# A change to a kernel

A Trainium2 kernel in raw Bass. Each change is traced through the code before it is run; then its result is given, and at the end why.

## The inputs

From the reference program:

~~~python
kernel_name = 'mk_sandwich_d1_jaxref_r8_64f40e'
~~~

The reference program's inputs, by name, type and shape:

~~~text
L0_attn_x: float32 [32, 256, 128]
L0_attn_Wq: float32 [128, 128]
L0_attn_bq: float32 [128]
L0_attn_Wk: float32 [128, 128]
L0_attn_bk: float32 [128]
L0_attn_Wv: float32 [128, 128]
L0_attn_bv: float32 [128]
L0_attn_Wo: float32 [128, 128]
L0_attn_bo: float32 [128]
L0_ffn_gamma_x: float32 [128]
L0_ffn_gamma_slot: float32 [128]
L0_ffn_slot_embeds: float32 [8, 64, 128]
L0_ffn_w1: float32 [128, 512]
L0_ffn_w2: float32 [512, 128]
~~~

## The kernel

This version passes the check below.

~~~python
import concourse.bass as bass
from concourse import mybir
from contextlib import ExitStack
def attention_and_slot_mixture(
    nc: bass.Bass,
    x: bass.AP, wq: bass.AP, bq: bass.AP, wk: bass.AP, bk: bass.AP, wv: bass.AP, bv: bass.AP,
    wo: bass.AP, bo: bass.AP, gamma_x: bass.AP, gamma_slot: bass.AP, slot_embeds: bass.AP,
    w1: bass.AP, w2: bass.AP, out: bass.AP,
):
    F32 = mybir.dt.float32
    F32R = mybir.dt.float32r
    ALU = mybir.AluOpType
    ACT = mybir.ActivationFunctionType
    AX = mybir.AxisListType
    NB, SEQ, DIM = x.shape
    P = 128
    NC = SEQ // P
    NH = 16
    HD = DIM // NH
    NE, NT, _ = slot_embeds.shape
    SLOTS = NE * NT
    SJ = SLOTS // P
    HID = w1.shape[1]
    FJ = HID // P
    KVF = NH * HD * HD
    FEAT = KVF + DIM
    HALF = KVF // 2
    HH = NH // 2
    QKV = 3 * DIM
    XW = DIM + 2
    NM = SJ + NC
    EPS_LN = 1e-5
    EPS_RMS = 1e-12
    ROOT_DIM = float(DIM) ** 0.5
    x_v = x.rearrange("b (c p) d -> b p c d", p=P)
    out_v = out.rearrange("b (c p) d -> b p c d", p=P)
    ctx = ExitStack()
    with ctx:
        def sb(name, shape, dt=F32):
            return ctx.enter_context(nc.sbuf_tensor(name, shape, dt))
        def pb(name, shape, dt=F32):
            return ctx.enter_context(nc.psum_tensor(name, shape, dt))
        def sem(name):
            return ctx.enter_context(nc.semaphore(name))
        ident = sb("ident", [P, P])
        tri_f = sb("tri_f", [P, P])
        tri = sb("tri", [P, P], F32R)
        ones_r = sb("ones_r", [P, P], F32R)
        ones_f = sb("ones_f", [1, P])
        blockmask = sb("blockmask", [2 * NM, NM])
        minus_half = sb("minus_half", [P, SJ])
        plus_half = sb("plus_half", [P, SJ])
        w_in = sb("w_in", [P, 4, DIM])
        b_row = sb("b_row", [1, 4 * DIM])
        bias = sb("bias", [P, 4 * DIM])
        wqkv_hi = sb("wqkv_hi", [P, QKV], F32R)
        wqkv_lo = sb("wqkv_lo", [P, QKV], F32R)
        wo_t = sb("wo_t", [P, DIM])
        gx_col = sb("gx_col", [P, 1])
        gs_col = sb("gs_col", [P, 1])
        se_in = sb("se_in", [P, SJ, DIM])
        se_sq = sb("se_sq", [P, SJ, DIM])
        se_norm = sb("se_norm", [P, SJ])
        se_f = sb("se_f", [P, SLOTS])
        se_hi = sb("se_hi", [P, SLOTS], F32R)
        se_lo = sb("se_lo", [P, SLOTS], F32R)
        w1_in = sb("w1_in", [P, HID])
        w1_hi = sb("w1_hi", [P, HID], F32R)
        w1_lo = sb("w1_lo", [P, HID], F32R)
        w2_in = sb("w2_in", [P, FJ, DIM])
        X = [sb(f"X{u}", [P, NC, DIM]) for u in range(2)]
        xh = sb("xh", [P, NC, DIM])
        xT_hi = sb("xT_hi", [P, SEQ], F32R)
        xT_lo = sb("xT_lo", [P, SEQ], F32R)
        qkv = sb("qkv", [P, NC, QKV])
        Q = [sb(f"Q{u}", [P, NC, DIM]) for u in range(2)]
        kv = sb("kv", [P, NC, FEAT])
        kv_hi = sb("kv_hi", [P, NC, FEAT], F32R)
        kv_lo = sb("kv_lo", [P, NC, FEAT], F32R)
        x_res = [sb(f"x_res{u}", [P, NC, DIM]) for u in range(2)]
        prod = sb("prod", [P, NC, FEAT])
        numden = sb("numden", [P, NC, DIM + NH])
        den_inv = sb("den_inv", [P, NC, NH])
        att = sb("att", [P, NC, DIM])
        attT = sb("attT", [P, SEQ])
        y = sb("y", [P, NC, DIM])
        x1 = [sb(f"x1_{u}", [P, NC, DIM]) for u in range(2)]
        x1_res = [sb(f"x1_res{u}", [P, NC, DIM]) for u in range(2)]
        xn = [sb(f"xn{u}", [P, NC, XW]) for u in range(2)]
        xnT_hi = sb("xnT_hi", [P, SEQ], F32R)
        xnT_lo = sb("xnT_lo", [P, SEQ], F32R)
        maxima = sb("maxima", [P, NM])
        neg_max = sb("neg_max", [P, 2 * NM], F32R)
        max_rows = sb("max_rows", [2 * NM, NM, P], F32R)
        disp = sb("disp", [P, NC, SLOTS])
        comb = [sb(f"comb{u}", [P, SJ, SEQ]) for u in range(2)]
        disp_inv = sb("disp_inv", [P, SJ])
        slots = sb("slots", [P, SJ, DIM])
        slT_hi = sb("slT_hi", [P, SLOTS], F32R)
        slT_lo = sb("slT_lo", [P, SLOTS], F32R)
        hid = sb("hid", [P, FJ, SLOTS])
        proc = sb("proc", [P, SJ, XW])
        comb_inv = sb("comb_inv", [P, NC])
        mix = sb("mix", [P, NC, DIM])
        mixh = sb("mixh", [P, NC, DIM])
        res = [sb(f"res{u}", [P, NC, DIM]) for u in range(2)]
        def stats_set(name):
            return (sb(name + "_st", [P, NC, 6]), sb(name + "_mv", [P, NC, 2]), sb(name + "_ve", [P, NC]),
                    sb(name + "_rs", [P, NC]))
        st_x, st_y, st_1, st_o = (stats_set("ln_" + n) for n in ("x", "y", "x1", "mix"))
        root_v = sb("root_v", [P, NC])
        rms_n = sb("rms_n", [P, NC])
        rms_inv = sb("rms_inv", [P, NC])
        rms_n2 = sb("rms_n2", [P, NC])
        scale_n = sb("scale_n", [P, NC])
        WB = pb("WB", [P, 2, 512])
        LA = pb("LA", [P, 2, 512])
        LB = pb("LB", [P, 2, 512])
        HB = pb("HB", [P, 2, 512])
        LBv = LB[:, :, :].rearrange("p g (j t) -> p (g j) t", t=SEQ)
        SL = LA[:, :, 0:2 * XW].rearrange("p g (j d) -> p g j d", d=XW)
        OB = HB[:, 1, 0:NC * XW].rearrange("p (c d) -> p c d", d=XW)
        PR = HB[:, 0, :].rearrange("p (j d) -> p j d", d=DIM)
        s_const = sem("s_const")
        s_wload = sem("s_wload")
        s_seload = sem("s_seload")
        s_pe0 = sem("s_pe0")
        s_sesum = sem("s_sesum")
        s_senorm = sem("s_senorm")
        s_dve0 = sem("s_dve0")
        s_setup = sem("s_setup")
        s_dve0s = sem("s_dve0s")
        x_loaded = [sem(f"x_loaded{u}") for u in range(2)]
        x_res_loaded = [sem(f"x_res_loaded{u}") for u in range(2)]
        x_stats, x_var, x_rstd, xh_ready, xT_done = (sem("s_" + n) for n in ("xst", "xve", "xrs", "xh", "xT"))
        xT_hi_ready, xT_lo_ready = sem("s_xThi"), sem("s_xTlo")
        qkv_done = [sem(f"s_qkv{c}") for c in range(NC)]
        biased = [sem(f"s_biased{c}") for c in range(NC)]
        q_ready, k_ready = sem("s_q"), sem("s_k")
        kv_built = sem("s_kv")
        kv_hi_ready = [sem(f"s_kvhi{c}") for c in range(NC)]
        kv_lo_ready = [sem(f"s_kvlo{c}") for c in range(NC)]
        UN = 2 * NC + 1
        cum_done = [sem(f"s_cum{k}") for k in range(UN)]
        prod_ready = [sem(f"s_prod{k}") for k in range(UN)]
        summed, den_ready, att_ready, att_T, attT_ready = (
            sem("s_" + n) for n in ("summed", "deninv", "att", "attTp", "attT"))
        wo_done, y_ready, y_stats, y_var, y_rstd, yh_ready, x1_ready = (
            sem("s_" + n) for n in ("wo", "y", "yst", "yve", "yrs", "yh", "x1"))
        x1_stats, x1_var, x1_rms, x1_inv, xn_ready, x1_saved = (
            sem("s_" + n) for n in ("x1st", "x1ve", "x1rms", "x1inv", "xn", "x1save"))
        x1_recip = sem("s_x1recip")
        x1_square, x1_root, x1_norm, x1_scale = (sem("s_x1" + n) for n in ("sq", "root", "norm", "scale"))
        xnT_done, xnT_hi_ready, xnT_lo_ready = sem("s_xnT"), sem("s_xnThi"), sem("s_xnTlo")
        la_done, lb_done, max_ready, neg_hi, neg_ready, maxT_done, rows_ready = (
            sem("s_" + n) for n in ("la", "lb", "max", "neghi", "neg", "maxT", "rows"))
        la_shifted, lb_shifted, disp_ready, comb_ready = (sem("s_" + n) for n in ("las", "lbs", "disp", "comb"))
        slots_done, slots_inv, slots_ready, slT_done, slT_hi_ready, slT_lo_ready = (
            sem("s_" + n) for n in ("sl", "slinv", "slots", "slT", "slThi", "slTlo"))
        hid_done = [sem(f"s_hid{f}") for f in range(FJ)]
        gelu_ready = [sem(f"s_gelu{f}") for f in range(FJ)]
        mix_done = [sem(f"s_mixdone{c}") for c in range(NC)]
        proc_done, proc_ready, mix_inv, mix_ready, mix_stats, mix_var, mix_rstd, mixh_ready, res_ready = (
            sem("s_" + n) for n in ("proc", "procs", "mixinv", "mixs", "mixst", "mixve", "mixrs", "mixh", "res"))
        stored = [sem(f"stored{u}") for u in range(2)]
        def after(eng, s, n):
            if not isinstance(n, int) or 0 <= n < NB:
                eng.wait_ge(s, n + 1)
        def after_apart(eng, s, n):
            value = n + 1 if isinstance(n, int) else eng.to_reg(n + 1)
            eng.wait_ge(s_const, 8)
            eng.wait_ge(s, value)
        def loaded(eng, s, n, u):
            eng.wait_ge(s[u], 16 * (n // 2 + 1) if isinstance(n, int) else 8 * (n - u + 2))
        STAGES = 5
        LOOP_FROM, LOOP_TO = 4, NB - STAGES - 1
        def pipeline(eng, step):
            def short(s):
                step(*[(s + k, (s + k) % 2) if 0 <= s + k < NB else None for k in range(STAGES)])
            for s in range(1 - STAGES, LOOP_FROM):
                short(s)
            with eng.Fori(LOOP_FROM // 2, LOOP_TO // 2) as m:
                for j in range(2):
                    step(*[(2 * m + (j + k), (j + k) % 2) for k in range(STAGES)])
            for s in range(LOOP_TO, NB):
                short(s)
        block = ctx.enter_context(nc.Block())
        @block.sync
        def _(sp):
            for i, w in enumerate((wq, wk, wv, wo)):
                sp.dma_start(w_in[:, i, :], w).then_inc(s_wload, 16)
            for i, b in enumerate((bq, bk, bv, bo)):
                sp.dma_start(b_row[0:1, i * DIM:(i + 1) * DIM], b.rearrange("(a n) -> a n", a=1)).then_inc(s_wload, 16)
            for u in range(2):
                sp.dma_start(X[u][:, :, :], x_v[u]).then_inc(x_loaded[u], 16)
            sp.dma_start(gx_col[:, :], gamma_x.rearrange("(p a) -> p a", a=1)).then_inc(s_seload, 16)
            sp.dma_start(gs_col[:, :], gamma_slot.rearrange("(p a) -> p a", a=1)).then_inc(s_seload, 16)
            se_v = slot_embeds.rearrange("e t d -> (e t) d").rearrange("(j p) d -> p j d", p=P)
            sp.dma_start(se_in[:, :, :], se_v).then_inc(s_seload, 16)
            sp.dma_start(w1_in[:, :], w1).then_inc(s_seload, 16)
            sp.dma_start(w2_in[:, :, :], w2.rearrange("(j p) d -> p j d", p=P)).then_inc(s_seload, 16)
            def row_of(view, n):
                if isinstance(n, int):
                    return view[n]
                return view[bass.ds(n, 1)].rearrange("b p c d -> p (b c) d")
            def store(n, u):
                after(sp, res_ready, n)
                sp.dma_start(row_of(out_v, n), res[u][:, :, :]).then_inc(stored[u], 16)
            def step(b, l, r, t, p):
                if p and not (isinstance(p[0], int) and p[0] + 2 >= NB):
                    n, u = p
                    after(sp, xh_ready, n)
                    sp.dma_start(X[u][:, :, :], row_of(x_v, n + 2)).then_inc(x_loaded[u], 16)
                if t:
                    n, u = t
                    after(sp, x1_ready, n - 2)
                    sp.dma_start(x_res[u][:, :, :], row_of(x_v, n)).then_inc(x_res_loaded[u], 16)
                if b and not (isinstance(b[0], int) and b[0] == 0):
                    store(b[0] - 1, 1 - b[1])
            pipeline(sp, step)
            store(NB - 1, (NB - 1) % 2)
            sp.wait_ge(stored[0], 16 * (NB // 2))
            sp.wait_ge(stored[1], 16 * (NB // 2))
        @block.gpsimd
        def _(pool):
            pool.memset(ident[:, :], 0.0).then_inc(s_const, 1)
            pool.memset(tri_f[:, :], 1.0).then_inc(s_const, 1)
            pool.memset(blockmask[:, :], 0.0).then_inc(s_const, 1)
            pool.memset(ones_r[:, :].bitcast(F32), 1.0)
            pool.memset(ones_f[:, :], 1.0)
            pool.memset(minus_half[:, :], -0.5)
            pool.memset(plus_half[:, :], 0.5)
            for u in range(2):
                pool.memset(xn[u][:, :, DIM:XW], 1.0)
            pool.memset(proc[:, :, DIM:XW], 1.0).then_inc(s_const, 1)
            pool.wait_ge(s_const, 4)
            pool.affine_select(out=ident[:, :], in_=ident[:, :], compare_op=ALU.not_equal, fill=1.0, base=0,
                               pattern=[[-1, P]], channel_multiplier=1).then_inc(s_const, 1)
            pool.affine_select(out=tri_f[:, :], in_=tri_f[:, :], compare_op=ALU.is_ge, fill=0.0, base=0,
                               pattern=[[1, P]], channel_multiplier=-1).then_inc(s_const, 1)
            pool.affine_select(out=blockmask[:, :], in_=blockmask[:, :], compare_op=ALU.not_equal, fill=1.0, base=0,
                               pattern=[[-1, NM]], channel_multiplier=1).then_inc(s_const, 1)
            pool.wait_ge(s_const, 7)
            pool.affine_select(out=blockmask[:, :], in_=blockmask[:, :], compare_op=ALU.not_equal, fill=1.0, base=-NM,
                               pattern=[[-1, NM]], channel_multiplier=1).then_inc(s_const, 1)
            pool.wait_ge(s_sesum, 1)
            pool.tensor_tensor(se_norm[:, :], se_norm[:, :], plus_half[:, :], ALU.pow).then_inc(s_senorm, 1)
            pool.wait_ge(s_senorm, 1)
            pool.tensor_scalar(se_norm[:, :], se_norm[:, :], EPS_RMS, 1.0, ALU.max, ALU.mult).then_inc(s_senorm, 1)
            def rstd(stats_done, var_done, rstd_done, st, n):
                _, mv, ve, rs = st
                after_apart(pool, stats_done, n)
                pool.tensor_scalar(ve[:, :], mv[:, :, 1], EPS_LN, 1.0, ALU.add, ALU.mult).then_inc(var_done, 1)
                after(pool, var_done, n)
                pool.tensor_tensor(rs[:, :], ve[:, :], minus_half[:, 0:NC], ALU.pow).then_inc(rstd_done, 1)
            def step(b, l, r, t, p):
                if t:
                    n, u = t
                    after(pool, kv_built, n)
                    after(pool, k_ready, n)
                    after(pool, cum_done[UN - 1], n - 1)
                    for c in range(NC):
                        after(pool, kv_hi_ready[c], n)
                        pool.tensor_tensor(kv_lo[:, c, :], kv[:, c, :], kv_hi[:, c, :].bitcast(F32), ALU.subtract)\
                            .then_inc(kv_lo_ready[c], 1)
                if l:
                    n, u = l
                    after_apart(pool, x1_ready, n)
                    after(pool, res_ready, n - 2)
                    pool.tensor_copy(x1_res[u][:, :, :], x1[u][:, :, :]).then_inc(x1_saved, 1)
                if r:
                    rstd(y_stats, y_var, y_rstd, st_y, r[0])
                if p:
                    n, u = p
                    after(pool, k_ready, n)
                    after(pool, biased[NC - 1], n)
                    after(pool, kv_hi_ready[NC - 1], n - 1)
                    after(pool, kv_lo_ready[NC - 1], n - 1)
                    for c in range(NC):
                        k_b = kv[:, c, KVF:FEAT].rearrange("p (h o e) -> p h o e", h=NH, o=1)\
                            .broadcast_to((P, NH, HD, HD))
                        v_b = qkv[:, c, 2 * DIM:QKV].rearrange("p (h d o) -> p h d o", h=NH, o=1)\
                            .broadcast_to((P, NH, HD, HD))
                        last = pool.tensor_tensor(kv[:, c, 0:KVF].rearrange("p (h d e) -> p h d e", h=NH, d=HD),
                                                  k_b, v_b, ALU.mult)
                    last.then_inc(kv_built, 1)
                if r:
                    n, u = r
                    rstd(x1_stats, x1_var, x1_rms, st_1, n)
                    mv, rs = st_1[1], st_1[3]
                    pool.tensor_scalar(root_v[:, :], mv[:, :, 1], float(DIM), 0.0, ALU.mult, ALU.add)\
                        .then_inc(x1_square, 1)
                    after(pool, x1_square, n)
                    pool.tensor_tensor(root_v[:, :], root_v[:, :], plus_half[:, 0:NC], ALU.pow).then_inc(x1_root, 1)
                    after(pool, x1_rms, n)
                    after(pool, x1_root, n)
                    after(pool, x1_inv, n - 1)
                    pool.tensor_tensor(rms_n[:, :], root_v[:, :], rs[:, :], ALU.mult).then_inc(x1_norm, 1)
                if p and not (isinstance(p[0], int) and p[0] + 1 >= NB):
                    rstd(x_stats, x_var, x_rstd, st_x, p[0] + 1)
                if b:
                    rstd(mix_stats, mix_var, mix_rstd, st_o, b[0])
            rstd(x_stats, x_var, x_rstd, st_x, 0)
            pipeline(pool, step)
        @block.scalar
        def _(act):
            def copy(dst, src):
                return act.activation(dst, src, ACT.Copy)
            def step(b, l, r, t, p):
                if b:
                    n, u = b
                    for f in range(FJ):
                        after(act, hid_done[f], n)
                        if f == 0:
                            after(act, proc_done, n - 1)
                        act.activation(hid[:, f, :], HB[:, f % 2, :], ACT.Gelu).then_inc(gelu_ready[f], 1)
                if p:
                    n, u = p
                    after(act, xT_done, n)
                    after(act, qkv_done[NC - 1], n - 1)
                    copy(xT_hi[:, :], WB[:, 1, 0:SEQ]).then_inc(xT_hi_ready, 1)
                if r:
                    n, u = r
                    after(act, att_T, n)
                    after(act, wo_done, n - 1)
                    copy(attT[:, :], WB[:, 0, 0:SEQ]).then_inc(attT_ready, 1)
                if p:
                    n, u = p
                    after(act, biased[NC - 1], n)
                    after(act, biased[0], n)
                    after(act, kv_hi_ready[NC - 1], n - 1)
                    after(act, kv_lo_ready[NC - 1], n - 1)
                    act.activation(kv[:, :, KVF:FEAT], qkv[:, :, DIM:2 * DIM], ACT.Exp).then_inc(k_ready, 1)
                    after(act, prod_ready[UN - 1], n - 2)
                    act.activation(Q[u][:, :, :], qkv[:, :, 0:DIM], ACT.Exp).then_inc(q_ready, 1)
                if b:
                    n, u = b
                    after(act, proc_done, n)
                    after(act, mix_done[NC - 1], n - 1)
                    copy(proc[:, :, 0:DIM], PR).then_inc(proc_ready, 1)
                if l:
                    n, u = l
                    after(act, la_shifted, n)
                    after(act, slots_done, n - 1)
                    for c in range(NC):
                        last = act.activation(disp[:, c, :], LA[:, c, :], ACT.Exp)
                    last.then_inc(disp_ready, 1)
                    after(act, lb_shifted, n)
                    after(act, mix_done[NC - 1], n - 2)
                    for g in range(2):
                        last = act.activation(comb[u][:, 2 * g:2 * g + 2, :], LBv[:, 2 * g:2 * g + 2, :], ACT.Exp)
                    last.then_inc(comb_ready, 1)
                act.preload_act_table(ACT.Gelu)
                if p:
                    n, u = p
                    after(act, kv_built, n)
                    after(act, k_ready, n)
                    after(act, cum_done[UN - 1], n - 1)
                    for c in range(NC):
                        copy(kv_hi[:, c, :], kv[:, c, :]).then_inc(kv_hi_ready[c], 1)
                if l:
                    n, u = l
                    after(act, slT_done, n)
                    after(act, hid_done[FJ - 1], n - 1)
                    copy(slT_hi[:, :], LB[:, 0, :]).then_inc(slT_hi_ready, 1)
                if r:
                    n, u = r
                    after(act, xnT_done, n)
                    after(act, lb_done, n - 1)
                    copy(xnT_hi[:, :], WB[:, 0, 0:SEQ]).then_inc(xnT_hi_ready, 1)
            pipeline(act, step)
        @block.tensor
        def _(pe):
            pe.wait_ge(s_const, 8)
            pe.wait_ge(s_wload, 16 * 8)
            for i in range(4):
                last = pe.transpose(WB[:, 0, i * P:(i + 1) * P], w_in[:, i, :], ident[:, :])
            last.then_inc(s_pe0, 1)
            pe.matmul(WB[:, 1, :], ones_f[0:1, :], b_row[0:1, :], start=True, stop=True).then_inc(s_pe0, 1)
            pe.wait_ge(s_dve0, 1)
            for j in range(SJ):
                last = pe.transpose(LA[:, 0, j * P:(j + 1) * P], se_in[:, j, :], ident[:, :])
            last.then_inc(s_pe0, 1)
            pe.wait_ge(s_setup, 1)
            def three(dst, a_hi, a_lo, b_hi, b_lo, start=True, stop=True):
                pe.matmul(dst, a_hi, b_hi, start=start, stop=False, skip_group_check=True)
                pe.matmul(dst, a_hi, b_lo, start=False, stop=False, skip_group_check=True)
                return pe.matmul(dst, a_lo, b_hi, start=False, stop=stop, skip_group_check=True)
            def hidden(n, u):
                after(pe, slT_hi_ready, n)
                after(pe, slT_lo_ready, n)
                for f in range(FJ):
                    if f == 0:
                        after(pe, proc_ready, n - 1)
                    elif f == 1:
                        after(pe, mix_ready, n - 1)
                    else:
                        after(pe, gelu_ready[f - 2], n)
                    cols = slice(f * P, (f + 1) * P)
                    three(HB[:, f % 2, :], w1_hi[:, cols], w1_lo[:, cols], slT_hi[:, :], slT_lo[:, :])\
                        .then_inc(hid_done[f], 1)
            def x_transpose(n, u):
                after(pe, xh_ready, n)
                after(pe, prod_ready[4], n - 2)
                if isinstance(n, int):
                    after(pe, biased[0], n - 1)
                for c in range(NC):
                    last = pe.transpose(WB[:, 1, c * P:(c + 1) * P], xh[:, c, :], ident[:, :])
                last.then_inc(xT_done, 1)
            def att_transpose(n, u):
                after(pe, att_ready, n)
                after(pe, xnT_hi_ready, n - 1)
                after(pe, xnT_lo_ready, n - 1)
                if isinstance(n, int):
                    after(pe, biased[1], n + 1)
                for c in range(NC):
                    last = pe.transpose(WB[:, 0, c * P:(c + 1) * P], att[:, c, :], ident[:, :])
                last.then_inc(att_T, 1)
            def project(n, u):
                after(pe, xT_hi_ready, n)
                after(pe, xT_lo_ready, n)
                for c in range(NC):
                    if c == 1:
                        after(pe, attT_ready, n - 2)
                        if isinstance(n, int):
                            after(pe, biased[1], n - 1)
                            after(pe, prod_ready[3], n - 2)
                    cols = slice(c * P, (c + 1) * P)
                    three(WB[:, 1 - c, 0:QKV], xT_hi[:, cols], xT_lo[:, cols], wqkv_hi[:, :], wqkv_lo[:, :])\
                        .then_inc(qkv_done[c], 1)
            def max_transpose(n, u):
                after(pe, neg_ready, n)
                after(pe, biased[0], n + 3)
                if isinstance(n, int):
                    after(pe, prod_ready[4], n + 1)
                pe.transpose(WB[0:2 * NM, 1, 0:P], neg_max[:, :].bitcast(F32), ident[:, :]).then_inc(maxT_done, 1)
            def attention_out(n, u):
                after(pe, attT_ready, n)
                after(pe, biased[1], n + 2)
                for c in range(NC):
                    last = pe.matmul(WB[:, 0, c * DIM:(c + 1) * DIM], attT[:, c * P:(c + 1) * P], wo_t[:, :],
                                     start=True, stop=True)
                last.then_inc(wo_done, 1)
            def cumulate(n, u, k):
                if k == 0:
                    after(pe, kv_hi_ready[0], n)
                    after(pe, kv_lo_ready[0], n)
                    after(pe, rows_ready, n - 2)
                    if isinstance(n, int):
                        after(pe, biased[0], n + 1)
                elif k == 1:
                    after(pe, y_ready, n - 1)
                    if isinstance(n, int):
                        after(pe, biased[1], n + 1)
                else:
                    after(pe, prod_ready[k - 2], n)
                    if k == 2:
                        after(pe, kv_hi_ready[1], n)
                        after(pe, kv_lo_ready[1], n)
                bank = (k + 1) % 2
                if k < 2 * NC:
                    c, f = k // 2, slice((k % 2) * HALF, (k % 2 + 1) * HALF)
                    tiles = [(c, WB[:, bank, 0:HALF], f)]
                else:
                    tiles = [(c, WB[:, bank, c * DIM:(c + 1) * DIM], slice(KVF, FEAT)) for c in range(NC)]
                for c, dst, f in tiles:
                    terms = [(ones_r, a[:, e, f]) for e in range(c) for a in (kv_hi, kv_lo)]
                    terms += [(tri, a[:, c, f]) for a in (kv_hi, kv_lo)]
                    for i, (m, a) in enumerate(terms):
                        last = pe.matmul(dst, m[:, :], a, start=(i == 0), stop=(i == len(terms) - 1))
                last.then_inc(cum_done[k], 1)
            def xn_transpose(n, u):
                after(pe, xn_ready, n)
                after(pe, prod_ready[3], n + 1)
                for c in range(NC):
                    last = pe.transpose(WB[:, 0, c * P:(c + 1) * P], xn[u][:, c, 0:DIM], ident[:, :])
                last.then_inc(xnT_done, 1)
            def logits(n, u):
                after(pe, xnT_hi_ready, n)
                after(pe, xnT_lo_ready, n)
                after(pe, slots_ready, n - 1)
                after(pe, slT_hi_ready, n - 1)
                after(pe, slT_lo_ready, n - 1)
                for c in range(NC):
                    cols = slice(c * P, (c + 1) * P)
                    last = three(LA[:, c, :], xnT_hi[:, cols], xnT_lo[:, cols], se_hi[:, :], se_lo[:, :], stop=False)
                last.then_inc(la_done, 1)
                for j in range(SJ):
                    cols = slice(j * P, (j + 1) * P)
                    last = three(LBv[:, j, :], se_hi[:, cols], se_lo[:, cols], xnT_hi[:, :], xnT_lo[:, :],
                                 start=(j % 2 == 0), stop=False)
                last.then_inc(lb_done, 1)
            def subtract_max(n, u):
                after(pe, rows_ready, n)
                rows_f = max_rows[:, :, :].rearrange("p m t -> p (m t)")
                for c in range(NC):
                    last = pe.matmul(LA[:, c, :], ones_r[0:2 * NM, :], rows_f[:, 0:SLOTS], start=False, stop=True,
                                     skip_group_check=True)
                last.then_inc(la_shifted, 1)
                for j in range(SJ):
                    last = pe.matmul(LBv[:, j, :], ones_r[0:2 * NM, :], rows_f[:, SLOTS:SLOTS + SEQ], start=False,
                                     stop=True, skip_group_check=True)
                last.then_inc(lb_shifted, 1)
            def gather_slots(n, u):
                after(pe, disp_ready, n)
                for j in range(SJ):
                    for c in range(NC):
                        last = pe.matmul(SL[:, j // 2, j % 2, 0:DIM + 1], disp[:, c, j * P:(j + 1) * P],
                                         xn[u][:, c, 0:DIM + 1], start=(c == 0), stop=(c == NC - 1))
                last.then_inc(slots_done, 1)
            def slots_transpose(n, u):
                after(pe, slots_ready, n)
                after(pe, comb_ready, n)
                for j in range(SJ):
                    last = pe.transpose(LB[:, 0, j * P:(j + 1) * P], slots[:, j, :], ident[:, :])
                last.then_inc(slT_done, 1)
            def process(n, u, tiles):
                for f in range(FJ):
                    after(pe, gelu_ready[f], n)
                for j in tiles:
                    for f in range(FJ):
                        last = pe.matmul(PR[:, j, :], hid[:, f, j * P:(j + 1) * P], w2_in[:, f, :],
                                         start=(f == 0), stop=(f == FJ - 1))
                if tiles[-1] == SJ - 1:
                    last.then_inc(proc_done, 1)
            def mixture(n, u, c):
                after(pe, proc_ready, n)
                after(pe, comb_ready, n)
                for j in range(SJ):
                    last = pe.matmul(OB[:, c, 0:DIM + 1], comb[u][:, j, c * P:(c + 1) * P],
                                     proc[:, j, 0:DIM + 1], start=(j == 0), stop=(j == SJ - 1))
                last.then_inc(mix_done[c], 1)
            def step(b, l, r, t, p):
                if b:
                    hidden(*b)
                if p:
                    x_transpose(*p)
                if l:
                    logits(*l)
                if r:
                    att_transpose(*r)
                if p:
                    project(*p)
                if b:
                    process(*b, (0, 1))
                if l:
                    max_transpose(*l)
                if r:
                    attention_out(*r)
                if b:
                    process(*b, (2, 3))
                if t:
                    cumulate(*t, 0)
                if l:
                    subtract_max(*l)
                if t:
                    for k in range(1, 4):
                        cumulate(*t, k)
                if l:
                    gather_slots(*l)
                if t:
                    for k in range(4, UN):
                        cumulate(*t, k)
                if l:
                    slots_transpose(*l)
                if b:
                    mixture(*b, 0)
                if r:
                    xn_transpose(*r)
                if b:
                    mixture(*b, 1)
            pipeline(pe, step)
        @block.vector
        def _(dve):
            dve.wait_ge(s_const, 8)
            dve.tensor_copy(tri[:, :], tri_f[:, :])
            dve.wait_ge(s_seload, 16 * 5)
            dve.tensor_tensor(se_sq[:, :, :], se_in[:, :, :], se_in[:, :, :], ALU.mult).then_inc(s_dve0s, 1)
            dve.wait_ge(s_dve0s, 1)
            dve.tensor_reduce(se_norm[:, :], se_sq[:, :, :], AX.X, ALU.add).then_inc(s_sesum, 1)
            dve.tensor_scalar(w1_in[:, :], w1_in[:, :], gx_col[:, 0:1], None, ALU.mult).then_inc(s_dve0s, 1)
            dve.wait_ge(s_dve0s, 2)
            dve.tensor_copy(w1_hi[:, :], w1_in[:, :]).then_inc(s_dve0s, 1)
            dve.wait_ge(s_dve0s, 3)
            dve.tensor_tensor(w1_lo[:, :], w1_in[:, :], w1_hi[:, :].bitcast(F32), ALU.subtract)
            dve.wait_ge(s_senorm, 2)
            dve.reciprocal(se_norm[:, :], se_norm[:, :]).then_inc(s_dve0s, 1)
            dve.wait_ge(s_dve0s, 4)
            dve.tensor_scalar(se_norm[:, :], se_norm[:, :], ROOT_DIM, None, ALU.mult).then_inc(s_dve0s, 1)
            dve.wait_ge(s_dve0s, 5)
            dve.tensor_tensor(se_in[:, :, :], se_in[:, :, :],
                              se_norm[:, :].rearrange("p (j o) -> p j o", o=1).broadcast_to((P, SJ, DIM)),
                              ALU.mult).then_inc(s_dve0, 1)
            dve.wait_ge(s_pe0, 1)
            dve.tensor_copy(wqkv_hi[:, :], WB[:, 0, 0:QKV]).then_inc(s_dve0s, 1)
            dve.tensor_copy(wo_t[:, :], WB[:, 0, QKV:QKV + DIM])
            dve.wait_ge(s_dve0s, 6)
            dve.tensor_tensor(wqkv_lo[:, :], WB[:, 0, 0:QKV], wqkv_hi[:, :].bitcast(F32), ALU.subtract)
            dve.wait_ge(s_pe0, 2)
            dve.tensor_copy(bias[:, :], WB[:, 1, :]).then_inc(s_dve0s, 1)
            dve.wait_ge(s_pe0, 3)
            dve.tensor_scalar(se_f[:, :], LA[:, 0, :], gx_col[:, 0:1], gs_col[:, 0:1], ALU.mult, ALU.mult)\
                .then_inc(s_dve0s, 1)
            dve.wait_ge(s_dve0s, 8)
            dve.tensor_copy(se_hi[:, :], se_f[:, :]).then_inc(s_dve0s, 1)
            dve.wait_ge(s_dve0s, 9)
            dve.tensor_tensor(se_lo[:, :], se_f[:, :], se_hi[:, :].bitcast(F32), ALU.subtract).then_inc(s_setup, 1)
            def low_part(dst, a, hi):
                return dve.tensor_tensor(dst, a, hi.bitcast(F32), ALU.subtract)
            def stats(st, src, ready, done, n, chain):
                s6, mv = st[0], st[1]
                if ready is not None:
                    after(dve, ready, n)
                for c in range(NC):
                    last = dve.bn_stats(s6[:, c, :], src[:, c, :])
                last.then_inc(chain, 1)
                after_apart(dve, chain, n)
                for c in range(NC):
                    last = dve.bn_aggr(mv[:, c, :], s6[:, c, :])
                last.then_inc(done, 1)
            x_chain, y_chain, x1_chain, mix_chain = (sem("s_ch" + n) for n in ("x", "y", "x1", "mix"))
            def normalise(dst, src, st, done):
                mv, rs = st[1], st[3]
                for c in range(NC):
                    last = dve.tensor_scalar(dst[:, c, :], src[:, c, :], mv[:, c, 0:1], rs[:, c:c + 1],
                                             ALU.subtract, ALU.mult)
                last.then_inc(done, 1)
            def x_stat(n, u):
                loaded(dve, x_loaded, n, u)
                stats(st_x, X[u], None, x_stats, n, x_chain)
            def x_norm(n, u):
                after(dve, x_rstd, n)
                after(dve, xT_done, n - 1)
                normalise(xh, X[u], st_x, xh_ready)
            def multiply(n, u, k):
                after(dve, cum_done[k], n)
                bank = (k + 1) % 2
                if k < 2 * NC:
                    c, g = k // 2, k % 2
                    q_b = Q[u][:, c, g * HH * HD:(g + 1) * HH * HD].rearrange("p (h o e) -> p h o e", h=HH, o=1)\
                        .broadcast_to((P, HH, HD, HD))
                    dve.tensor_tensor(prod[:, c, g * HALF:(g + 1) * HALF].rearrange("p (h d e) -> p h d e", h=HH, d=HD),
                                      WB[:, bank, 0:HALF].rearrange("p (h d e) -> p h d e", h=HH, d=HD),
                                      q_b, ALU.mult).then_inc(prod_ready[k], 1)
                else:
                    dve.tensor_tensor(prod[:, :, KVF:FEAT], WB[:, bank, 0:NC * DIM].rearrange("p (c d) -> p c d", c=NC),
                                      Q[u][:, :, :], ALU.mult).then_inc(prod_ready[k], 1)
            def attention(n, u):
                for k in range(UN):
                    after(dve, prod_ready[k], n)
                dve.tensor_reduce(numden[:, :, :], prod[:, :, :].rearrange("p c (f e) -> p c f e", e=HD),
                                  AX.X, ALU.add).then_inc(summed, 1)
                after(dve, summed, n)
                dve.reciprocal(den_inv[:, :, :], numden[:, :, DIM:DIM + NH]).then_inc(den_ready, 1)
                after(dve, den_ready, n)
                after(dve, att_T, n - 1)
                dve.tensor_tensor(att[:, :, :].rearrange("p c (h d) -> p c h d", h=NH),
                                  numden[:, :, 0:DIM].rearrange("p c (h d) -> p c h d", h=NH),
                                  den_inv[:, :, :].rearrange("p c (h o) -> p c h o", o=1)
                                  .broadcast_to((P, NC, NH, HD)), ALU.mult).then_inc(att_ready, 1)
            def maxima_rows(n, u):
                after(dve, maxT_done, n)
                after(dve, lb_shifted, n - 1)
                dve.tensor_tensor(max_rows[:, :, :],
                                  WB[0:2 * NM, 1, 0:P].rearrange("p (o t) -> p o t", o=1).broadcast_to((2 * NM, NM, P)),
                                  blockmask[:, :].rearrange("p (m o) -> p m o", o=1).broadcast_to((2 * NM, NM, P)),
                                  ALU.mult).then_inc(rows_ready, 1)
            def row_maxima(n, u):
                after(dve, la_done, n)
                after(dve, neg_ready, n - 1)
                dve.tensor_reduce(maxima[:, SJ:NM], LA[:, :, :], AX.X, ALU.max)
                after(dve, lb_done, n)
                dve.tensor_reduce(maxima[:, 0:SJ], LBv, AX.X, ALU.max).then_inc(max_ready, 1)
                after(dve, max_ready, n)
                after(dve, maxT_done, n - 1)
                dve.tensor_scalar(neg_max[:, 0:NM], maxima[:, :], -1.0, None, ALU.mult).then_inc(neg_hi, 1)
                after(dve, neg_hi, n)
                dve.scalar_tensor_tensor(out=neg_max[:, NM:2 * NM], in0=maxima[:, :], scalar=-1.0,
                                         in1=neg_max[:, 0:NM].bitcast(F32), op0=ALU.mult, op1=ALU.subtract)\
                    .then_inc(neg_ready, 1)
            def finish(n, u):
                after(dve, mix_rstd, n)
                normalise(mixh, mix, st_o, mixh_ready)
                after(dve, mixh_ready, n)
                after(dve, x1_saved, n)
                if not isinstance(n, int) or n >= 2:
                    loaded(dve, stored, n - 2, u)
                dve.tensor_tensor(res[u][:, :, :], mixh[:, :, :], x1_res[u][:, :, :], ALU.add)\
                    .then_inc(res_ready, 1)
            def step(b, l, r, t, p):
                if p:
                    x_norm(*p)
                if r:
                    attention(*r)
                if p:
                    n, u = p
                    after(dve, xT_hi_ready, n)
                    after(dve, qkv_done[NC - 1], n - 1)
                    low_part(xT_lo[:, :], WB[:, 1, 0:SEQ], xT_hi[:, :]).then_inc(xT_lo_ready, 1)
                if l:
                    row_maxima(*l)
                if p:
                    n, u = p
                    after(dve, kv_built, n - 1)
                    after(dve, q_ready, n - 1)
                    for c in range(NC):
                        after(dve, qkv_done[c], n)
                        dve.tensor_tensor(qkv[:, c, :], WB[:, 1 - c, 0:QKV], bias[:, 0:QKV], ALU.add)\
                            .then_inc(biased[c], 1)
                if l:
                    maxima_rows(*l)
                if b and not (isinstance(b[0], int) and b[0] == 0):
                    finish(b[0] - 1, 1 - b[1])
                if r:
                    n, u = r
                    after(dve, wo_done, n)
                    dve.tensor_tensor(y[:, :, :], WB[:, 0, 0:NC * DIM].rearrange("p (c d) -> p c d", c=NC),
                                      bias[:, QKV:QKV + DIM].rearrange("p (o d) -> p o d", o=1)
                                      .broadcast_to((P, NC, DIM)), ALU.add).then_inc(y_ready, 1)
                    stats(st_y, y, y_ready, y_stats, n, y_chain)
                if p and not (isinstance(p[0], int) and p[0] + 1 >= NB):
                    x_stat(p[0] + 1, 1 - p[1])
                if t:
                    n, u = t
                    after(dve, q_ready, n)
                    after(dve, summed, n - 1)
                    multiply(n, u, 0)
                    multiply(n, u, 1)
                if r:
                    n, u = r
                    after(dve, y_rstd, n)
                    normalise(y, y, st_y, yh_ready)
                    after(dve, yh_ready, n)
                    loaded(dve, x_res_loaded, n, u)
                    after(dve, x1_saved, n - 2)
                    after(dve, xn_ready, n - 2)
                    dve.tensor_tensor(x1[u][:, :, :], y[:, :, :], x_res[u][:, :, :], ALU.add).then_inc(x1_ready, 1)
                    stats(st_1, x1[u], x1_ready, x1_stats, n, x1_chain)
                if t:
                    n, u = t
                    multiply(n, u, 2)
                    multiply(n, u, 3)
                if l:
                    n, u = l
                    after(dve, slots_done, n)
                    dve.reciprocal(disp_inv[:, :].rearrange("p (g j) -> p g j", g=2), SL[:, :, :, DIM])\
                        .then_inc(slots_inv, 1)
                    after(dve, slots_inv, n)
                    after(dve, slT_done, n - 1)
                    dve.tensor_tensor(slots[:, :, :].rearrange("p (g j) d -> p g j d", g=2), SL[:, :, :, 0:DIM],
                                      disp_inv[:, :].rearrange("p (g j o) -> p g j o", g=2, o=1)
                                      .broadcast_to((P, 2, 2, DIM)), ALU.mult).then_inc(slots_ready, 1)
                if t:
                    n, u = t
                    multiply(n, u, 4)
                if r:
                    n, u = r
                    after(dve, x1_norm, n)
                    dve.tensor_scalar(rms_n2[:, :], rms_n[:, :], EPS_RMS, 1.0 / ROOT_DIM, ALU.max, ALU.mult)\
                        .then_inc(x1_inv, 1)
                    after(dve, x1_inv, n)
                    dve.reciprocal(rms_inv[:, :], rms_n2[:, :]).then_inc(x1_recip, 1)
                    after(dve, x1_recip, n)
                    after(dve, x1_rms, n)
                    dve.tensor_tensor(scale_n[:, :], rms_inv[:, :], st_1[3][:, :], ALU.mult).then_inc(x1_scale, 1)
                    after(dve, x1_scale, n)
                    after(dve, slots_done, n - 2)
                    for c in range(NC):
                        last = dve.tensor_scalar(xn[u][:, c, 0:DIM], x1[u][:, c, :], st_1[1][:, c, 0:1],
                                                 scale_n[:, c:c + 1], ALU.subtract, ALU.mult)
                    last.then_inc(xn_ready, 1)
                if l:
                    n, u = l
                    after(dve, slT_hi_ready, n)
                    after(dve, hid_done[FJ - 1], n - 1)
                    low_part(slT_lo[:, :], LB[:, 0, :], slT_hi[:, :]).then_inc(slT_lo_ready, 1)
                if r:
                    n, u = r
                    after(dve, xnT_hi_ready, n)
                    after(dve, lb_done, n - 1)
                    low_part(xnT_lo[:, :], WB[:, 0, 0:SEQ], xnT_hi[:, :]).then_inc(xnT_lo_ready, 1)
                if b:
                    n, u = b
                    after(dve, mix_done[0], n)
                    after(dve, mix_done[1], n)
                    dve.reciprocal(comb_inv[:, :], OB[:, :, DIM]).then_inc(mix_inv, 1)
                    after(dve, mix_inv, n)
                    dve.tensor_tensor(mix[:, :, :], OB[:, :, 0:DIM],
                                      comb_inv[:, :].rearrange("p (c o) -> p c o", o=1).broadcast_to((P, NC, DIM)),
                                      ALU.mult).then_inc(mix_ready, 1)
                    stats(st_o, mix, mix_ready, mix_stats, n, mix_chain)
            x_stat(0, 0)
            pipeline(dve, step)
            finish(NB - 1, (NB - 1) % 2)
_INS = ["L0_attn_x", "L0_attn_Wq", "L0_attn_bq", "L0_attn_Wk", "L0_attn_bk", "L0_attn_Wv", "L0_attn_bv",
        "L0_attn_Wo", "L0_attn_bo", "L0_ffn_gamma_x", "L0_ffn_gamma_slot", "L0_ffn_slot_embeds",
        "L0_ffn_w1", "L0_ffn_w2"]
def kernel(**inputs):
    import numpy as _np
    import concourse.bacc as _bacc
    from concourse import mybir as _mybir
    from concourse.bass_utils import run_bass_kernel_spmd as _run
    nc = _bacc.Bacc("TRN2", target_bir_lowering=False, num_devices=1)
    arrays, args = {}, []
    for name in _INS:
        a = _np.ascontiguousarray(inputs[name])
        arrays[f"in_{name}_dram"] = a
        args.append(nc.dram_tensor(f"in_{name}_dram", a.shape, _mybir.dt.from_np(a.dtype), kind="ExternalInput").ap())
    shape = inputs["L0_attn_x"].shape
    args.append(nc.dram_tensor("out_0_dram", shape, _mybir.dt.float32, kind="ExternalOutput").ap())
    attention_and_slot_mixture(nc, *args)
    r = _run(nc, [arrays], core_ids=[0])
    return r.results[0]["out_0_dram"]
~~~

## The check

Each version is built for the chip and then run in the instruction-level simulator with its race detector on. The run must end, and the outputs must be finite and agree with the reference within bounds. A version can fail by a data race, a semaphore race, a deadlock, NaN or inf, wrong values, a read of memory that it has not written, or a refusal by the build. The simulator fills memory that was never written with NaN and refuses most reads of bytes that still belong to an earlier tile. The race detector takes semaphore waits and drains, with what follows from them, as order. Queue order serves between TensorE's matmuls and transposes, except in the row-tile case below; on another engine it does not order a compute instruction's write after an earlier compute instruction's read, whatever the distance. It also counts as data races, when nothing orders them, two engines on one PSUM bank and 32-partition quadrant, reads included; two matmuls from different row tiles of one tiling mode into one bank and quadrant; and two Pool instructions in which different Q7 cores both read or both write the same 16 partitions, the cores being counted from each operand's start partition. A wait on an engine's compute instruction covers its earlier compute instructions. Most reads of SBUF or PSUM bytes last written under another tensor's name are refused, padding included.

## Change 1, to the kernel above

~~~diff
--- before.py
+++ after.py
@@ -108,6 +108,9 @@
             return (sb(name + "_st", [P, NC, 6]), sb(name + "_mv", [P, NC, 2]), sb(name + "_ve", [P, NC]),
                     sb(name + "_rs", [P, NC]))
         st_x, st_y, st_1, st_o = (stats_set("ln_" + n) for n in ("x", "y", "x1", "mix"))
+        neg_mean = sb("neg_mean", [P, NC])
+        shift_x = sb("shift_x", [P, NC])
+        shift_o = sb("shift_o", [P, NC])
         root_v = sb("root_v", [P, NC])
         rms_n = sb("rms_n", [P, NC])
         rms_inv = sb("rms_inv", [P, NC])
@@ -162,6 +165,8 @@
         mix_done = [sem(f"s_mixdone{c}") for c in range(NC)]
         proc_done, proc_ready, mix_inv, mix_ready, mix_stats, mix_var, mix_rstd, mixh_ready, res_ready = (
             sem("s_" + n) for n in ("proc", "procs", "mixinv", "mixs", "mixst", "mixve", "mixrs", "mixh", "res"))
+        x_shift, mix_shift, x_neg, mix_neg = (
+            sem("s_" + n) for n in ("xshift", "mixshift", "xneg", "mixneg"))
         stored = [sem(f"stored{u}") for u in range(2)]
         def after(eng, s, n):
             if not isinstance(n, int) or 0 <= n < NB:
@@ -253,6 +258,21 @@
                 pool.tensor_scalar(ve[:, :], mv[:, :, 1], EPS_LN, 1.0, ALU.add, ALU.mult).then_inc(var_done, 1)
                 after(pool, var_done, n)
                 pool.tensor_tensor(rs[:, :], ve[:, :], minus_half[:, 0:NC], ALU.pow).then_inc(rstd_done, 1)
+            def shift(st, dst, rstd_done, neg_done, shift_done, n):
+                pool.tensor_scalar(neg_mean[:, :], st[1][:, :, 0], -1.0, 0.0, ALU.mult, ALU.add).then_inc(neg_done, 1)
+                after(pool, neg_done, n)
+                after(pool, rstd_done, n)
+                pool.tensor_tensor(dst[:, :], neg_mean[:, :], st[3][:, :], ALU.mult).then_inc(shift_done, 1)
+            def x_rstd_shift(n):
+                after_apart(pool, xh_ready, n - 1)
+                rstd(x_stats, x_var, x_rstd, st_x, n)
+                shift(st_x, shift_x, x_rstd, x_neg, x_shift, n)
+            def finish(n, u):
+                after(pool, mixh_ready, n)
+                after(pool, x1_saved, n)
+                if not isinstance(n, int) or n >= 2:
+                    loaded(pool, stored, n - 2, u)
+                pool.tensor_tensor(res[u][:, :, :], mixh[:, :, :], x1_res[u][:, :, :], ALU.add).then_inc(res_ready, 1)
             def step(b, l, r, t, p):
                 if t:
                     n, u = t
@@ -263,6 +283,8 @@
                         after(pool, kv_hi_ready[c], n)
                         pool.tensor_tensor(kv_lo[:, c, :], kv[:, c, :], kv_hi[:, c, :].bitcast(F32), ALU.subtract)\
                             .then_inc(kv_lo_ready[c], 1)
+                if b and not (isinstance(b[0], int) and b[0] == 0):
+                    finish(b[0] - 1, 1 - b[1])
                 if l:
                     n, u = l
                     after_apart(pool, x1_ready, n)
@@ -297,16 +319,33 @@
                     after(pool, x1_inv, n - 1)
                     pool.tensor_tensor(rms_n[:, :], root_v[:, :], rs[:, :], ALU.mult).then_inc(x1_norm, 1)
                 if p and not (isinstance(p[0], int) and p[0] + 1 >= NB):
-                    rstd(x_stats, x_var, x_rstd, st_x, p[0] + 1)
+                    x_rstd_shift(p[0] + 1)
                 if b:
                     rstd(mix_stats, mix_var, mix_rstd, st_o, b[0])
+                    shift(st_o, shift_o, mix_rstd, mix_neg, mix_shift, b[0])
             rstd(x_stats, x_var, x_rstd, st_x, 0)
+            shift(st_x, shift_x, x_rstd, x_neg, x_shift, 0)
             pipeline(pool, step)
+            finish(NB - 1, (NB - 1) % 2)
         @block.scalar
         def _(act):
             def copy(dst, src):
                 return act.activation(dst, src, ACT.Copy)
+            def normalise(dst, src, st, shift, done):
+                for c in range(NC):
+                    last = act.activation(dst[:, c, :], src[:, c, :], ACT.Identity, bias=shift[:, c:c + 1],
+                                          scale=st[3][:, c:c + 1])
+                last.then_inc(done, 1)
+            def mix_norm(n):
+                after(act, mix_shift, n)
+                after(act, res_ready, n - 1)
+                normalise(mixh, mix, st_o, shift_o, mixh_ready)
             def step(b, l, r, t, p):
+                if p:
+                    n, u = p
+                    after(act, x_shift, n)
+                    after(act, xT_done, n - 1)
+                    normalise(xh, X[u], st_x, shift_x, xh_ready)
                 if b:
                     n, u = b
                     for f in range(FJ):
@@ -319,6 +358,8 @@
                     after(act, xT_done, n)
                     after(act, qkv_done[NC - 1], n - 1)
                     copy(xT_hi[:, :], WB[:, 1, 0:SEQ]).then_inc(xT_hi_ready, 1)
+                if b and not (isinstance(b[0], int) and b[0] == 0):
+                    mix_norm(b[0] - 1)
                 if r:
                     n, u = r
                     after(act, att_T, n)
@@ -356,19 +397,21 @@
                     after(act, kv_built, n)
                     after(act, k_ready, n)
                     after(act, cum_done[UN - 1], n - 1)
-                    for c in range(NC):
-                        copy(kv_hi[:, c, :], kv[:, c, :]).then_inc(kv_hi_ready[c], 1)
+                    copy(kv_hi[:, 0, :], kv[:, 0, :]).then_inc(kv_hi_ready[0], 1)
                 if l:
                     n, u = l
                     after(act, slT_done, n)
                     after(act, hid_done[FJ - 1], n - 1)
                     copy(slT_hi[:, :], LB[:, 0, :]).then_inc(slT_hi_ready, 1)
+                if p:
+                    copy(kv_hi[:, 1, :], kv[:, 1, :]).then_inc(kv_hi_ready[1], 1)
                 if r:
                     n, u = r
                     after(act, xnT_done, n)
                     after(act, lb_done, n - 1)
                     copy(xnT_hi[:, :], WB[:, 0, 0:SEQ]).then_inc(xnT_hi_ready, 1)
             pipeline(act, step)
+            mix_norm(NB - 1)
         @block.tensor
         def _(pe):
             pe.wait_ge(s_const, 8)
@@ -627,11 +670,8 @@
                 last.then_inc(done, 1)
             def x_stat(n, u):
                 loaded(dve, x_loaded, n, u)
+                after(dve, x_shift, n - 1)
                 stats(st_x, X[u], None, x_stats, n, x_chain)
-            def x_norm(n, u):
-                after(dve, x_rstd, n)
-                after(dve, xT_done, n - 1)
-                normalise(xh, X[u], st_x, xh_ready)
             def multiply(n, u, k):
                 after(dve, cum_done[k], n)
                 bank = (k + 1) % 2
@@ -678,18 +718,7 @@
                 dve.scalar_tensor_tensor(out=neg_max[:, NM:2 * NM], in0=maxima[:, :], scalar=-1.0,
                                          in1=neg_max[:, 0:NM].bitcast(F32), op0=ALU.mult, op1=ALU.subtract)\
                     .then_inc(neg_ready, 1)
-            def finish(n, u):
-                after(dve, mix_rstd, n)
-                normalise(mixh, mix, st_o, mixh_ready)
-                after(dve, mixh_ready, n)
-                after(dve, x1_saved, n)
-                if not isinstance(n, int) or n >= 2:
-                    loaded(dve, stored, n - 2, u)
-                dve.tensor_tensor(res[u][:, :, :], mixh[:, :, :], x1_res[u][:, :, :], ALU.add)\
-                    .then_inc(res_ready, 1)
             def step(b, l, r, t, p):
-                if p:
-                    x_norm(*p)
                 if r:
                     attention(*r)
                 if p:
@@ -709,8 +738,6 @@
                             .then_inc(biased[c], 1)
                 if l:
                     maxima_rows(*l)
-                if b and not (isinstance(b[0], int) and b[0] == 0):
-                    finish(b[0] - 1, 1 - b[1])
                 if r:
                     n, u = r
                     after(dve, wo_done, n)
@@ -785,13 +812,13 @@
                     after(dve, mix_done[1], n)
                     dve.reciprocal(comb_inv[:, :], OB[:, :, DIM]).then_inc(mix_inv, 1)
                     after(dve, mix_inv, n)
+                    after(dve, mixh_ready, n - 1)
                     dve.tensor_tensor(mix[:, :, :], OB[:, :, 0:DIM],
                                       comb_inv[:, :].rearrange("p (c o) -> p c o", o=1).broadcast_to((P, NC, DIM)),
                                       ALU.mult).then_inc(mix_ready, 1)
                     stats(st_o, mix, mix_ready, mix_stats, n, mix_chain)
             x_stat(0, 0)
             pipeline(dve, step)
-            finish(NB - 1, (NB - 1) % 2)
 _INS = ["L0_attn_x", "L0_attn_Wq", "L0_attn_bq", "L0_attn_Wk", "L0_attn_bk", "L0_attn_Wv", "L0_attn_bv",
         "L0_attn_Wo", "L0_attn_bo", "L0_ffn_gamma_x", "L0_ffn_gamma_slot", "L0_ffn_slot_embeds",
         "L0_ffn_w1", "L0_ffn_w2"]
~~~

### Trace

1. The hunks, in order.
- New SBUF [P, NC] tiles `neg_mean`, `shift_x`, `shift_o`.
- New semaphores `x_shift`, `mix_shift`, `x_neg`, `mix_neg`.
- Pool gains `shift`, `x_rstd_shift` and `finish`. `finish(b-1)` sits before the `x1_res` copy. `shift` follows the x and mix `rstd`, including the prologue. There is a tail `finish`.
- ScalarE gains `normalise` (Identity with pointer scale and bias). It writes `xh` at step start and `mixh` after the `xT_hi` copy, with a tail `mix_norm`. The `kv_hi` copies are split around `slT_hi`.
- VectorE loses `x_norm` and `finish`. `x_stat` gains a wait on `x_shift` n-1, and the `mix` write a wait on `mixh_ready` n-1.

2. Stages in step s: b=s, l=s+1, r=s+2, t=s+3, p=s+4. Operand legality: `tensor_scalar(..., -1.0, 0.0, ALU.mult, ALU.add)` has the form of the existing `root_v` line. Pool touches only SBUF, and all its new operands start at partition 0. The Trainium skill lets an ACTIVATE take scale and bias as per-partition [128,1] pointers; `st[3][:, c:c+1]` and `shift[:, c:c+1]` are that. The formula x·rs − mean·rs equals (x−mean)·rs, and `bn_aggr` column 0 was already used as the mean. The space growth is a few bytes per partition.

3. `neg_mean` serves both shifts. Can the mix shift overwrite it while the x product still reads? Between them Pool runs `rstd(mix_stats, ...)`, whose `after(pool, var_done, n)` waits on a Pool instruction issued after the x product, so it covers that read. In the other direction the next x `rstd` has its own `x_var` wait. Both directions close there.

4. `rs` and `shift_x` of st_x: Pool rewrites them for n while ScalarE may read n-1. `x_rstd_shift` begins with `after_apart(pool, xh_ready, n - 1)`. At p=0, n=1 this waits for value 1; in the loop it is p+1. The prologue n=0 has no earlier reader. ScalarE's RAW on `rs` holds because `shift` waits `rstd_done` before raising `x_shift`.

5. st_x `mv` and the six-word stats: VectorE rewrites them in `x_stat(n)`. Pool now reads the mean later than the variance. `after(dve, x_shift, n - 1)` follows both Pool reads, and also follows `x_stats` n-1, so the old `bn_aggr` read is finished too. At s=-4, where no r work adds self-waits, `x_stat(1)` waits `x_shift` ≥ 1. Clean.

6. The mix side: `mix` n is written after `mixh_ready` n-1, hence after ScalarE read `mix`, `rs`, `shift_o` and after Pool read `mv`. Pool's `ve`, `rs` and `shift_o` for n come after `mix_stats` n, which follows that same wait. `mixh` n waits `res_ready` n-1, Pool's read of it. For n=0 `after` skips, rightly.

7. `res` and `x1_res`: `finish` waits `mixh_ready`, `x1_saved` n, and `stored` for n-2. Dynamic case j=0: n=2m-1, u=1, value 8·(2m-2)=16(m-1); stores 1, 3, ..., 2m-3 number m-1, so it matches. The `x1_res` copy for l=s+1 waits `res_ready` of s-1, raised by Pool's own `finish(b-1)`. Is that issued earlier in the queue? Yes, just above `if l:`. At s=1, `finish(0)` precedes the copy of n=2; at s=0 neither applies.

8. `xh_ready` moved from VectorE to ScalarE, so TensorE no longer inherits VectorE's progress from it. Does `x_transpose` still have order before overwriting WB bank 1? Bank 1 is read by VectorE through `biased[0]`, `maxima_rows` and `multiply` 0, 2, 4. In a middle step the last of these is multiply 4 of t in step s-1, item s+2 = n-2, and `after(pe, prod_ready[4], n - 2)` waits for it, covering the earlier ones. At s=-3 (n=1) no t ran, but the static `biased[0]` n-1 wait serves. At s=-4 `s_setup` covers the bias copy.

9. Bank 0 likewise: `att_transpose` waits `att_ready` from VectorE and `xnT_hi`/`xnT_lo` n-1; `project` c=1 follows `attT_ready` n-2 or, statically, `biased[1]` n-1 and `prod_ready[3]` n-2. `cumulate` 1 waits `y_ready` n-1, and at s=-3 `biased[1]`. LA and HB users wait on `slots_ready`, `mix_ready` and `proc_ready` explicitly. Nothing there leaned on `xh_ready`.

10. Removed VectorE waits: `x_rstd` n, `xT_done` n-1, `mix_rstd` n, `mixh_ready` n, `x1_saved` n, `stored`. Remaining writers keep their own: `x1[u]` waits `x1_saved` n-2; `qkv` waits `kv_built` and `q_ready` n-1; `xT_lo` waits `qkv_done` n-1; st_y `mv` follows `y_rstd` n-1; st_1 `mv` follows `x1_norm` n-1, after Pool's `root_v` read. VectorE's own reuse of `y`, `numden`, `maxima` and `comb_inv` is covered by its waits on `y_ready`, `prod_ready`, `neg_ready` and `mix_ready`.

11. SP reload of X[u] after `xh_ready` n: the chain `x_stats` → Pool → `x_shift` → ScalarE → `xh_ready` covers the `bn_stats` reads as well. `xh` reuse waits `xT_done` n-1.

12. Could the new arrows form a cycle? ScalarE opens step s on `x_shift` s+4, produced by Pool near the end of step s-1; that needs `xh_ready` s+3 (ScalarE, start of s-1) and VectorE's `x_stat(s+4)` of s-1. `mix_norm(s-1)` needs `mix_shift` s-1 from the end of Pool's step s-1 and `res_ready` s-2 from Pool's step s-1. Pool's `finish(s-1)` then needs ScalarE past Gelu(s) and `xT_hi`, which need TensorE `hidden(s)` and `x_transpose(s+4)`; neither waits on Pool in step s. VectorE's `mix(s)` comes at its step end. No cycle appears.

13. The `kv_hi` split: `kv_hi[1]` now follows the `slT_done` wait. `slots_transpose(s+1)` follows `cumulate` of s+3, whose `kv_hi` was copied in step s-1. The waits above `kv_hi[0]` (`kv_built`, `cum_done`) stand earlier on the same engine for the same p, so they hold for both.

14. The tail: after the pipeline `mix_norm(NB-1)` waits `mix_shift` NB-1 and `res_ready` NB-2; Pool's `finish(NB-1)` follows, then SP's store. All counts are reached.

15. Weighing: no race, stale read or cycle was found. The riskiest new access is TensorE's WB bank 1 overwrite after `xh_ready` changed engine, closed by `after(pe, prod_ready[4], n - 2)` with the static `biased[0]` wait; next is shared `neg_mean`, closed by `after(pool, var_done, n)`. The forecast is that the version will pass.

Verdict before the run: it passes the check (chance of passing: 86 in 100).

### Result

The version passed the check.

## Why change 1 passed

A near version deadlocked:

~~~text
DeadlockException: Deadlock detected!
simulate(): machine quiescent with 20 timeline(s) still parked — deadlock:
  Core 0: PL waits for an instruction of its own.
  The program has branches, so an instruction said to be still to come may never run.
  Core 0: PL is stuck at I-406 (TensorCopy, kernel.py:290): s_res (Sem202) is 0 and must be >= 1. PL I-409 (TensorTensor, kernel.py:275) would add 1, but comes 2 instructions after this wait, on the same
~~~

From that version to this one:

~~~diff
--- before.py
+++ after.py
@@ -284,4 +284,6 @@
                         pool.tensor_tensor(kv_lo[:, c, :], kv[:, c, :], kv_hi[:, c, :].bitcast(F32), ALU.subtract)\
                             .then_inc(kv_lo_ready[c], 1)
+                if b and not (isinstance(b[0], int) and b[0] == 0):
+                    finish(b[0] - 1, 1 - b[1])
                 if l:
                     n, u = l
@@ -289,6 +291,4 @@
                     after(pool, res_ready, n - 2)
                     pool.tensor_copy(x1_res[u][:, :, :], x1[u][:, :, :]).then_inc(x1_saved, 1)
-                if b and not (isinstance(b[0], int) and b[0] == 0):
-                    finish(b[0] - 1, 1 - b[1])
                 if r:
                     rstd(y_stats, y_var, y_rstd, st_y, r[0])
~~~

The easiest place to break is Pool's own queue. Moving `finish` there makes Pool both raise and await `res_ready`. In step s, `l` is item s+1, so the copy into `x1_res[u]` runs `after(pool, res_ready, n - 2)`, which needs item s-1. The only instruction that raises it is the addition in `finish(b[0] - 1, 1 - b[1])` of that same step. This version issues that call just above `if l:`.

The near version issued it below the copy. At s=1 the copy of n=2 needs value 1, while `finish(0)`, which would raise it, stands behind the wait. The message says exactly this: `s_res` is 0 and must be >= 1, and the Pool instruction that would add 1 comes 2 instructions after the wait. The deciding rule, from code and message: an engine blocked at a wait never reaches its own later increment. The old kernel was protected because VectorE ran `finish`.

The new position does not block either: `finish(s-1)` needs `x1_saved` from the copy in step s-2, the store of item s-3, which SP issues in its step s-2, and `mixh_ready`, whose ScalarE chain needs nothing Pool issues later in step s. A chip run is not run.

The trace in hindsight. Step 7 decided it: it asked whether `finish(b-1)` is issued earlier in Pool's queue than the copy waiting on it, and placed both at s=1. Step 12 closed the cross-engine cycles.

Step 8 is false in "TensorE no longer inherits VectorE's progress from it". `xh_ready` n still follows `x_shift` n, hence VectorE's `x_stats` n; step 11 uses that chain. What is lost is at most the VectorE work after `x_stat` in step s-1, multiply 4 included, and the `prod_ready[4]` wait covers all of it that reads WB bank 1, so the conclusion stands. The step's list of VectorE's bank 1 reads also leaves out the `xT_lo` subtraction, which VectorE issues before `biased[0]` and which the same waits cover.

Step 10 names the wrong wait for `y`. `y_ready` is raised by the write of `y` itself, before `y` is read; what orders the next write after the last read, the addition into `x1[u]`, is VectorE's wait on `x1_ready` in `stats(st_1, x1[u], x1_ready, x1_stats, n, x1_chain)`. The change leaves that wait in place.

The pass settles, in the simulator, the bank and `neg_mean` questions of steps 3, 8 and 9.

To carry over. When work that raises a semaphore moves onto an engine that also waits on it, check for a middle step that the raising instruction stands before that wait in the engine's program.
